# A change to a kernel

A Trainium2 kernel in raw Bass. Each change is traced through the code before it is run; then its result is given, and at the end why.

## The inputs

The reference program's inputs, by name, type and shape:

~~~text
x: float32 [6250, 128]
src: int32 [200000]
dst: int32 [200000]
edge_attr_64: float32 [200000, 64]
L0_gnn_W_e: float32 [64, 128]
L0_gnn_b_e: float32 [128]
L0_gnn_eps: float32 [1]
L0_gnn_W1: float32 [128, 256]
L0_gnn_b1: float32 [256]
L0_gnn_gamma: float32 [256]
L0_gnn_beta: float32 [256]
L0_gnn_W2: float32 [256, 128]
L0_gnn_b2: float32 [128]
L1_gnn_W0: float32 [128, 128]
L1_gnn_b0: float32 [128]
L1_gnn_W1: float32 [128, 128]
L1_gnn_b1: float32 [128]
L1_gnn_W2: float32 [128, 128]
L1_gnn_b2: float32 [128]
~~~

## The kernel

This version passes the check below. Parts that the changes do not touch are left out, as marked.

~~~python
from contextlib import ExitStack
import concourse.bass as bass
from concourse import mybir
F32 = mybir.dt.float32
F32R = mybir.dt.float32r
BF16 = mybir.dt.bfloat16
F16 = mybir.dt.float16
U8 = mybir.dt.uint8
U16 = mybir.dt.uint16
I32 = mybir.dt.int32
ALU = mybir.AluOpType
ACT = mybir.ActivationFunctionType
AX_X = mybir.AxisListType.X
P = 128
J = 8
GE = P * J
W = 72
R = 4
D = 20
DP = D // 4
HP = 4
HQ = HP // 2
ROWP = HP + 2
XB = 5
RB = 24
LB = 4
RE = 2
RING = 5
BEHIND = 2
ENDS = "DAPDADAPDADAP"
# ... lines 31 to 34 left out
PC = 7
CB = 25
BY_DVE = 4
WIDE = 2
# ... lines 39 to 44 left out
DIAG_AT = 16
# ... lines 46 to 49 left out
def build(nc, E, x_flat, x_rows, x_cols, src_slots, src_chunks, dst_rows, dst_slots, dst_chunks, edge_cols, we_rows, be_row, par_cols,
          w1_rows, w2_rows, wg_rows, b2_row, out):
    N, F = out.shape
    FE = edge_cols.shape[1] // 2
    H = w1_rows.shape[1]
    NT = cdiv(N, P)
    NP = NT * P
    NL = N - (NT - 1) * P
# ... lines 58 to 64 left out
    CH = G * J
    NCHK = cdiv(E, P)
    HC = NT * DP
    HB = NT * D
    NBLK = cdiv(N, D)
    LOOPS = NBLK * D
    NPR = cdiv(E, 2 * P)
    PIECES = NT // PC
    NCB = cdiv(NBLK, CB)
    LASTC = N - CB * D * (NCB - 1)
    NB = cdiv(N, 512)
    NB4 = cdiv(NT, 4)
# ... lines 77 to 80 left out
    x1s = nc.dram_tensor("x1_spill", (NP, F), F32)
# ... lines 82 to 84 left out
    with ExitStack() as ctx:
        def sb(name, shape, dt=F32):
            return ctx.enter_context(nc.sbuf_tensor(name, shape, dt))
        def sem(name):
            return ctx.enter_context(nc.semaphore(name))
        def here():
            return cdiv(nc.sbuf_base, 32) * 32
        ones = sb("ones", [P, P])
        ones_b = sb("ones_b", [P, P], BF16)
        ident = sb("ident", [P, P])
# ... lines 95 to 97 left out
        tiny = sb("tiny", [P, 1])
# ... lines 99 to 101 left out
        be = sb("be", [P, 2, F])
# ... lines 103 to 110 left out
        flag = sb("flag", [P, 4])
        sums = sb("sums", [1, 1])
        flag_i = sb("flag_i", [1, 2], I32)
# ... lines 114 to 116 left out
        stats = sb("stats", [P, NT, 6])
        stat2 = sb("stat2", [P, 2, NB, 6])
        mv = sb("mv", [P, NT, 2])
        rstd = sb("rstd", [P, NT])
        shift = sb("shift", [P, NT])
# ... lines 122 to 140 left out
        scale = sb("scale", [P, CH])
# ... lines 142 to 145 left out
        dead_end = nc.sbuf_base
        acc_at = here()
        acc = sb("acc", [P, 2, NA])
        z_at = here()
        z = sb("z", [P, 2, NP])
        hT = z[:, 0, :]
        dinv_r = acc[:, 1, 0:NP]
# ... lines 153 to 158 stand in the diff
        dst_c = zf[:, 3072:3072 + CH].bitcast(I32)
        src_c = zf[:, 4640:4640 + CH].bitcast(I32)
# ... lines 161 to 181 left out
        rowt_at = cdiv(wide_at + WIDE * PC * CB * D * 4, 32) * 32
        halves_at = rowt_at + 2 * 2 * 2048
        halves = nc.alloc_sbuf_tensor_at("halves", [P, 2, NT, F], F32R, offset=halves_at)
        rowt = nc.alloc_sbuf_tensor_at("rowt", [P, 2, 512], F32, offset=rowt_at)
        cut = nc.alloc_sbuf_tensor_at("cut", [P, 2, 512], F32, offset=rowt_at + 4096)
        wide = nc.alloc_sbuf_tensor_at("wide", [P, WIDE, PC, CB * D], F32R, offset=wide_at)
# ... lines 188 to 193 stand in the diff
        psS = ctx.enter_context(nc.psum_tensor("psS", [P, 512], F32))
        psT0 = psA[:, 4, :]
        psE = [psE0, psA[:, 0:2, :].rearrange("p b (a e) -> p (b a) e", e=P)]
        psT = [psT0, psA[:, 2, :]]
        ring = psA[:, :, :].rearrange("p b n -> p (b n)")
        win = psS[:, 0:2 * W].rearrange("p (a w) -> p a w", a=2)
# ... lines 200 to 214 left out
        step = sem("step")
# ... lines 216 to 250 left out
        o_ok = sem("o_ok")
        x1_ok = sem("x1_ok")
        x1_out = sem("x1_out")
        x1_back = sem("x1_back")
# ... lines 255 to 263 left out
        var_ok = sem("var_ok")
        dev_ok = sem("dev_ok")
# ... lines 266 to 269 left out
        over_ok = sem("over_ok")
        over_mm = sem("over_mm")
        flag_ok = sem("flag_ok")
        a_in = [sem(f"a_in{k}") for k in range(2)]
        looped = sem("looped")
        wide_ve = sem("wide_ve")
        wide_act = sem("wide_act")
# ... lines 277 to 281 left out
        d_taken = sem("d_taken")
        d_split = sem("d_split")
        d_out = sem("d_out")
        d_h = sem("d_h")
        f_mm = sem("f_mm")
        f_ok = sem("f_ok")
        fa_ok = sem("fa_ok")
# ... lines 289 to 294 stand in the diff
        SPE = [mybir.EngineType.SP]
        ACTE = [mybir.EngineType.Activation]
        PEE = [mybir.EngineType.PE]
# ... lines 298 to 307 left out
        def either(eng, engines, k, general_path):
            eng.wait_ge(flag_ok, k + 1)
            general = number(engines, flag_i[0:1, k:k + 1], 0, 1)
# ... lines 311 to 313 left out
                apart(eng)
        def size(g):
# ... lines 316 to 321 stand in the diff
            return sum(not alone(k) for k in range(q + 1))
        def ready_after(c):
            return min((PC * c + PC - 1) // 4 + 1, NB4 - 1)
        def blocks_in(b):
            return min(CB, NBLK - CB * b)
        def widen(q, b, t0, t1):
            nb = blocks_in(b)
            to = wide[:, q % WIDE, t0:t1, 0:nb * D].rearrange("p a (k d) -> p a k d", d=D // 2)
            c = q % PIECES
            fro = of_sources(b_slot(q), 0, nb, PC * c + t0, PC * c + t1).rearrange("p k (a d) -> p a k d", d=D // 2)
            return to, fro
        def of_sources(slot, k0, k1, t0, t1):
# ... lines 334 to 339 stand in the diff
            sp.dma_start(eaT[:, g % RE, :, :], edge_cols[g, :, :, :]).then_inc(ea_in[g % RE], 16)
        sem_s = {n: sem("s_" + n) for n in ("idx", "dst", "rel", "zero", "cols", "agg0", "stage", "ea", "rows", "prod",
                                              "sum", "msg", "relk", "hot", "mm", "done")}
        sem_g = {n: sem("g_" + n) for n in ("idx", "dst", "rel", "turn0", "h0", "hw", "row", "table", "self", "acc0", "stage", "rows",
                                              "relk", "hot", "mm", "done", "scaled", "h")}
# ... lines 345 to 357 left out
            act.wait_ge(sems["done"], at * KW + g * KW + 1)
# ... lines 359 to 366 left out
        def edge_columns(pe, slot, n):
            for half in range(2):
                pe.matmul(psE0[0:n, 4 * half:4 * half + 4, :].rearrange("p j f -> p (j f)"), ones_b[:, 0:n],
                          edge_bias[:, :, :].rearrange("p j f -> p (j f)"), start=True, stop=True)
                for q in range(2 * half, 2 * half + 2):
                    mm = pe.matmul(psE0[0:n, 2 * q:2 * q + 2, :].rearrange("p j f -> p (j f)"), eaT[:, slot, q, 0:n], we[:, :],
                                   start=False, stop=True, skip_group_check=True)
            return mm
        def general_window_mm(pe, sems, at, g, n, degrees):
            with pe.Fori(0, KW) as k:
                pe.wait_ge(sems["hot"], at * KW + g * KW + k + 1)
                pe.wait_ge(sems["done"], at * KW + g * KW + k + 1)
                for j in range(J):
                    mm = pe.matmul(psS[:, 0:W], g_rows[0:n, j, :], onehot[0:n, 0, j, :], start=(j == 0), stop=(j == J - 1))
                if degrees:
                    high = onehot[0:n, 0, :, :].bitcast(BF16).rearrange("p j (w h) -> p j w h", h=2)
                    for j in range(J):
                        mm = pe.matmul(psS[:, W:2 * W], ones_b[0:n, :], high[:, j, :, 1], start=(j == 0), stop=(j == J - 1))
                mm.then_inc(sems["mm"], 1)
# ... lines 386 to 394 left out
                ve.wait_ge(sems["mm"], at * KW + g * KW + k + 1)
# ... lines 396 to 399 left out
                ve.tensor_tensor(to, part, to, ALU.add).then_inc(sems["done"], 1)
# ... lines 401 to 405 left out
                sp.wait_ge(sem_s["done"], g * KW + 1)
# ... lines 407 to 409 left out
            sp.wait_ge(sem_s["done"], G * KW + 1)
# ... lines 411 to 426 left out
            pe.wait_ge(sem_s["done"], G * KW + 1)
        def general_sum_ve(ve):
# ... lines 429 to 433 left out
            ve.tensor_scalar(acc[:, 0, 0:NP], acc[:, 0, 0:NP], one_eps[:, 0:1], None, ALU.mult).then_inc(sem_s["agg0"], 1)
# ... lines 435 to 437 left out
            ve.engine_nop().then_inc(sem_s["done"], 1)
            ve.engine_nop().then_inc(sem_s["relk"], 1)
            def body(g, n):
# ... lines 441 to 443 left out
                ve.wait_ge(sem_s["done"], g * KW + 1)
                general_window_add(ve, sem_s, 0, g, n, True)
            general_groups(ve, body)
# ... lines 447 to 452 stand in the diff
                    sp.wait_ge(sem_g["row"], lay * NB4 + (b + 1))
# ... lines 454 to 463 stand in the diff
                act.wait_ge(sem_g["acc0"], lay * NB + NB)
                general_groups(act, lambda g, n: general_stage(act, sem_g, lay * G, g, n))
                for b in range(NB):
                    n = min(512, NP - 512 * b)
                    act.wait_ge(sem_g["scaled"], lay * NB + (b + 1))
# ... lines 469 to 474 stand in the diff
                n = min(8, NT - 8 * b)
                if b >= 2:
                    pe.wait_ge(sem_g["h0"], b - 1)
                for t in range(n):
                    mm = pe.transpose(psE[b % 2][:, t, :], x1b[:, 8 * b + t, :], ident[:, :])
                mm.then_inc(sem_g["turn0"], 1)
            pe.wait_ge(sem_g["h0"], NB8)
            for lay in range(3):
                if lay > 0:
                    pe.wait_ge(sem_g["h"], lay * NB)
                for b in range(NB4):
# ... lines 486 to 488 left out
                    for t in range(n):
                        mm = pe.matmul(psT[b % 2][:, P * t:P * t + P], hT[:, P * (4 * b + t):P * (4 * b + t) + P],
                                       wg[:, lay, :], start=True, stop=True)
                    mm.then_inc(sem_g["hw"], 1)
                for b in range(NB):
# ... lines 494 to 496 left out
                    mm = pe.matmul(psE[b % 2][:, 0:4, :].rearrange("p a e -> p (a e)")[:, 0:n], wg[:, lay, :],
                                   hT[:, 512 * b:512 * b + n], start=True, stop=True)
                    mm.then_inc(sem_g["self"], 1)
                def body(g, n):
                    pe.wait_ge(sem_g["rows"], 16 * J * (lay * G) + 16 * J * g + 16 * J)
                    apart(pe)
# ... lines 503 to 508 stand in the diff
            ve.tensor_copy(rel[0:TP, GF, :], g_dst[0:TP, GF, :]).then_inc(sem_g["rel"], 1)
            for b in range(NB8):
                n = min(8, NT - 8 * b)
                ve.wait_ge(sem_g["turn0"], b + 1)
                ve.tensor_copy(hT[:, 1024 * b:1024 * b + P * n], psE[b % 2][:, 0:n, :].rearrange("p a e -> p (a e)")
                               ).then_inc(sem_g["h0"], 1)
            ve.wait_ge(sem_g["rel"], 2)
            ve.engine_nop().then_inc(sem_g["done"], 1)
            ve.engine_nop().then_inc(sem_g["relk"], 1)
            for lay in range(3):
# ... lines 519 to 526 left out
                for b in range(NB):
                    n = min(512, NP - 512 * b)
                    ve.wait_ge(sem_g["self"], lay * NB + (b + 1))
                    ve.tensor_tensor(acc[:, 0, 512 * b:512 * b + n], psE[b % 2][:, 0:4, :].rearrange("p a e -> p (a e)")[:, 0:n],
                                     dinv_r[:, 512 * b:512 * b + n], ALU.mult).then_inc(sem_g["acc0"], 1)
# ... lines 532 to 534 left out
                ve.wait_ge(sem_g["done"], (lay + 1) * G * KW + 1)
                for b in range(NB):
                    n = min(512, NP - 512 * b)
# ... lines 538 to 543 stand in the diff
            sp.dma_start(idx[:, :, :], src_slots[:, :, :]).then_inc(idx_in, 16)
            for g in range(RE):
# ... lines 546 to 561 left out
            for s in range(G + 1):
                if s + RE < G:
                    load_ea(sp, s + RE)
                if s >= 1:
                    at = numbers(SPE, tab[2:3, HQ * (s - 1):HQ * s], 0, NBLK + 6)
# ... lines 567 to 576 left out
            for lay in range(3):
                for b in range(NCB):
# ... lines 579 to 581 left out
                    elif lay == 0 and b == 1:
                        for r in range(NB4):
                            n = min(4, NT - 4 * r)
                            sp.wait_ge(x1_ok, r + 1)
                            sp.dma_start(x1s[4 * r * P:(4 * r + n) * P, :].rearrange("(t p) f -> p t f", p=P),
                                         xn[:, 4 * r:4 * r + n, :]).then_inc(x1_out, 16)
                        sp.wait_ge(o_mm, NB4)
                    if q >= 2 * PIECES:
                        sp.wait_ge(wide_ve, shares_ve(q - PIECES - 1))
# ... lines 591 to 609 stand in the diff
                    allow_small_or_imprecise_dtypes=True).then_inc(const_ok, 1)
            gp.iota(iota_r[:, :, 0:2 * HC // ODD], [[2 * HC // ODD, ODD], [1, 2 * HC // ODD]], base=0, channel_multiplier=0,
                    allow_small_or_imprecise_dtypes=True).then_inc(const_ok, 1)
            gp.iota(pid[:, :], [[1, 1]], base=0, channel_multiplier=1,
                    allow_small_or_imprecise_dtypes=True).then_inc(const_ok, 1)
            gp.iota(iota_w[:, :], [[1, W]], base=0, channel_multiplier=0,
# ... lines 616 to 618 left out
            gp.memset(ones[:, :], 1.0).then_inc(const_ok, 1)
            gp.memset(ones_b[:, :], 1.0).then_inc(const_ok, 1)
            gp.memset(tiny[:, :], 1e-5).then_inc(const_ok, 1)
            gp.memset(csum[:, :, :], 0.0).then_inc(const_ok, 1)
            gp.wait_ge(idx_in, 16)
            for g in range(G):
                if g == 2:
                    gp.memset(acc[:, 1, :], 0.0).then_inc(deg0_ok, 1)
                    gp.memset(acc[:, 0, NP:NA], 0.0).then_inc(deg0_ok, 1)
                if g >= R:
                    gp.wait_ge(win_mm, g - R + 1)
                for j in range(J):
                    gp.indirect_dma_start(gath[0:size(g), g % R, j, :], None, x_flat[:, :],
                                          bass.IndirectOffsetOnAxis(ap=idx[0:size(g), g, j:j + 1], axis=0)
                                          ).then_inc(rows_in[g % R], 16)
            either(gp, POOLE, 0, general_sum_pool)
            for b in range(NB4):
                n = min(4, NT - 4 * b)
                gp.wait_ge(ln_inv, b + 1)
# ... lines 638 to 650 stand in the diff
            act.dma_start(be[:, 0, :], be_row.partition_broadcast(P)).then_inc(be_in, 16)
            act.dma_start(we[:, :], we_rows[:, :]).then_inc(we_in, 16)
# ... lines 653 to 677 left out
            def low_hots(s):
                if s >= LB:
                    act.wait_ge(chunk_mm, HQ * (s - LB + 1))
                for q in range(J):
                    ins = act.activation(lows[:, s % LB, q, :], iota_c[:, 0:P], ACT.Abs, bias=low2[:, J * s + q:J * s + q + 1], scale=-1.0)
# ... lines 683 to 689 left out
            for s in range(G):
                at = numbers(ACTE, tab[1:2, HQ * s:HQ * s + HQ], 0, (RING - 1) * 512)
# ... lines 692 to 709 left out
            def rectified_bn(b):
                n = min(512, N - 512 * b)
                for h in range(2):
                    act.activation(z[:, h, 512 * b:512 * b + n], z[:, h, 512 * b:512 * b + n], ACT.Relu,
                                   bias=bn[:, h, 3:4], scale=bn[:, h, 2:3]).then_inc(y_ok, 1)
# ... lines 715 to 719 left out
            for b in range(NB4 + 1):
# ... lines 721 to 724 left out
                if b == 6:
                    act.wait_ge(col_mm, 1)
                    act.activation(dinv_c[:, :], psS[:, 0:NT], ACT.Sqrt, bias=1.0).then_inc(dev_c, 1)
            def root_of_degrees(b):
                n = CB * D if b < NCB - 1 else LASTC
                part = dinv_r[:, CB * D * b:CB * D * b + n]
                act.activation(part, part, ACT.Sqrt, bias=1.0).then_inc(dev_r, 1)
            def widen_act(q, b):
                act.wait_ge(looped, q // PIECES + 1)
# ... lines 734 to 737 left out
                to, fro = widen(q, b, 0 if alone(q) else BY_DVE, PC)
                if q < NCB * PIECES:
# ... lines 740 to 745 stand in the diff
                if b == 0 and lay == 0:
                    act.wait_ge(x1_out, 16 * NB4)
                elif b == 0:
                    act.wait_ge(wide_used2, lay * NCB * PIECES)
                act.activation(halves[:, 0, 4 * b:4 * b + n, :], cut[:, b % 2, 0:P * n].rearrange("p (a e) -> p a e", a=n),
                               ACT.Copy).then_inc(d_high, 1)
            def relu_out(lay, b):
                n = CB * D if b < NCB - 1 else LASTC
                act.wait_ge(d_out, lay * NCB + (b + 1))
                act.activation(hT[:, CB * D * b:CB * D * b + n], rowt[:, b % 2, 0:n], ACT.Relu, bias=bg[:, lay:lay + 1]
                               ).then_inc(d_h, 1)
            for lay in range(3):
# ... lines 758 to 760 left out
                for g in range(NB4):
                    high_half(lay, g)
                    for c in range(PIECES - WIDE):
                        if ready_after(c) == g:
                            widen_act(unit(lay, 0, c + WIDE), 0)
                if lay == 0:
                    root_of_degrees(0)
                for b in range(1, NCB):
                    for c in range(PIECES):
# ... lines 770 to 791 stand in the diff
                pe.wait_ge(ea_in[g % RE], 16 * (g // RE + 1))
                if g >= 1:
                    pe.wait_ge(sum_ok, g)
                edge_columns(pe, g % RE, size(g)).then_inc(edge_mm, 1)
            def window(s):
# ... lines 797 to 801 left out
                if s == FLAG_STEP:
                    pe.wait_ge(bad_ok, 1)
                    pe.transpose(psS[0:1, 2 * P:3 * P], flag[:, 1:2], ident[:, :]).then_inc(over_mm, 1)
# ... lines 805 to 808 left out
            def chunk_pair(p, even_at, odd_at, clear_at):
# ... lines 810 to 818 left out
                for k in (2 * p, 2 * p + 1):
                    for half, at in enumerate((even_at, odd_at)):
                        mm = pe.matmul(ring[:, HC * half:][:, bass.ds(at, HC)], lows[:, (k // J) % LB, k % J, :], hot[:, k % RB, HC * half:HC * half + HC],
# ... lines 822 to 825 left out
            for t in range(2):
                mm = pe.matmul(psS[:, P * t:P * t + P], ones[:, :], diag[:, t, :], start=True, stop=True)
# ... lines 828 to 834 left out
            for s in range(G):
                row = 3 * HP * s
                at = numbers(PEE, tab[0:1, row:row + 3 * HP], 0, (RING - 1) * 512)
# ... lines 838 to 846 left out
            for b in range(NB):
# ... lines 848 to 850 left out
                for h in range(2):
                    mm = pe.matmul(psE[b % 2][:, 4 * h:4 * h + 4, :].rearrange("p a e -> p (a e)")[:, 0:n],
                                   w1[:, P * h:P * h + P], acc[:, 0, 512 * b:512 * b + n], start=True, stop=True)
                mm.then_inc(mlp_mm, 1)
            def second_product(b):
# ... lines 856 to 859 left out
                for t in range(4 * b, 4 * b + n):
                    m = min(P, N - P * t)
                    for h in range(2):
                        mm = pe.matmul(psT[b % 2][0:m, P * (t % 4):P * (t % 4) + P], z[:, h, P * t:P * t + m],
                                       w2[:, h, :], start=(h == 0), stop=(h == 1))
                mm.then_inc(o_mm, 1)
            def turned_rows(b):
# ... lines 867 to 870 left out
                for t in range(n):
                    mm = pe.transpose(psE[b % 2][:, t, :], xn[:, 4 * b + t, :], ident[:, :])
                mm.then_inc(t_mm, 1)
            for b in range(NB4 + 3):
                if b == 4:
                    pe.wait_ge(deg_in, 16)
                    pe.transpose(psS[:, 0:NT], degt[:, :], ident[0:NT, 0:NT]).then_inc(col_mm, 1)
# ... lines 878 to 883 left out
            def rows_times_weights(lay, b):
                n = min(4, NT - 4 * b)
                if lay > 0:
                    pe.wait_ge(d_h, (lay - 1) * NCB + min((512 * b + P * n - 1) // (CB * D), NCB - 1) + 1)
                if b >= 2:
                    pe.wait_ge(d_taken, lay * NB4 + (b - 1))
                for t in range(n):
# ... lines 891 to 896 stand in the diff
                for b in range(NCB):
                    n = CB * D if b < NCB - 1 else LASTC
                    if b >= 2:
# ... lines 900 to 905 stand in the diff
                            if alone(q):
                                if a == 0:
                                    pe.wait_ge(wide_act, q + 1)
                            elif a == 0:
                                pe.wait_ge(wide_ve, shares_ve(q))
                            elif a == BY_DVE:
                                pe.wait_ge(wide_act, q + 1)
                            if b == 0 and t % 4 == 0:
                                if t // 4 + 3 < NB4:
                                    rows_times_weights(lay, t // 4 + 3)
                                pe.wait_ge(d_split, lay * NB4 + (t // 4 + 1))
                                pe.wait_ge(d_high, lay * NB4 + (t // 4 + 1))
                            for half in range(2):
                                mm = pe.matmul(dest[:, 0:n], halves[:, half, t, :], wide[:, q % WIDE, a, 0:n],
                                               start=(t == 0 and half == 0), stop=True,
                                               skip_group_check=not (t == 0 and half == 0))
# ... lines 922 to 941 stand in the diff
            def link(ins):
                ins.then_inc(step, 1)
                steps[0] += 1
                ve.wait_ge(step, steps[0])
            ve.wait_ge(const_ok, N_CONST)
            link(ve.tensor_scalar(ident[:, :], iota_c[:, 0:P], pid[:, 0:1], None, ALU.is_equal))
            ve.tensor_scalar(diagonal[:, :], iota_c[:, 0:DIAG], pid[:, 0:1], float(DIAG_AT), ALU.subtract, ALU.is_equal
# ... lines 949 to 1080 left out
            for s in range(G):
                at = base_of(s)
# ... lines 1083 to 1101 left out
                if s == 8:
                    ve.wait_ge(x_in, 16)
                    ve.wait_ge(par_in, 16 * N_PAR)
                    for t0, t1, m in ((0, NT - 1, P), (NT - 1, NT, NL)):
                        ins = ve.tensor_tensor(xn[0:m, t0:t1, :], xn[0:m, t0:t1, :],
# ... lines 1107 to 1114 left out
            ve.engine_nop().then_inc(flag_ok, 1)
            either(ve, DVEE, 0, general_sum_ve)
            for b in range(NB):
                n = min(512, N - 512 * b)
                ve.wait_ge(z_ok, 2 * (b + 1))
                for h in range(2):
                    ve.bn_stats(stat2[:, h, b, :], z[:, h, 512 * b:512 * b + n]).then_inc(step, 1)
                    steps[0] += 1
            ve.wait_ge(step, steps[0])
            for h in range(2):
                ve.bn_aggr(bn[:, h, 0:2], stat2[:, h, :, :].rearrange("p b s -> p (b s)")).then_inc(bn_ok, 1)
            ve.wait_ge(root_ok, 2)
            for h in range(2):
                link(ve.reciprocal(bn[:, h, 2:3], bn[:, h, 2:3]))
                link(ve.tensor_tensor(bn[:, h, 2:3], bn[:, h, 2:3], cols[:, 2 + h:3 + h], ALU.mult))
# ... lines 1130 to 1153 stand in the diff
                part = xn[0:m, 4 * b:4 * b + n, :]
                ve.wait_ge(o_mm, b + 1)
                ve.tensor_tensor(part, psT[b % 2][0:m, 0:P * n].rearrange("p (a e) -> p a e", a=n), part, ALU.add
                                 ).then_inc(o_ok, 1)
                ve.wait_ge(o_ok, b + 1)
                for t in range(4 * b, 4 * b + n):
                    ve.bn_stats(stats[:, t, :], xn[:, t, :]).then_inc(ln_stat, 1)
                ve.wait_ge(ln_stat, 4 * b + n)
                for t in range(4 * b, 4 * b + n):
                    ins = ve.bn_aggr(mv[:, t, :], stats[:, t, :])
                ins.then_inc(ln_var, 1)
            def inverse(b):
                n = min(4, NT - 4 * b)
                ve.wait_ge(ln_dev, b + 1)
                ve.reciprocal(rstd[:, 4 * b:4 * b + n], rstd[:, 4 * b:4 * b + n]).then_inc(ln_ok, 1)
# ... lines 1169 to 1202 left out
            def add_self_loops(load):
# ... lines 1204 to 1207 left out
                for t in range(lo // P, cdiv(hi, P)):
                    k0, k1 = max(lo, P * t) // D, cdiv(min(hi, P * t + P), D)
                    part = of_sources(load % 2, k0 - CB * b, k1 - CB * b, t, t + 1)
                    at = DIAG_AT + D * k0 - P * t
                    ins = ve.tensor_tensor(part, diagonal[:, at:at + D * (k1 - k0)].rearrange("p (k d) -> p k d", d=D // 2), part, ALU.add)
                ins.then_inc(looped, 1)
            def low_half(lay, b):
# ... lines 1215 to 1217 left out
                if lay > 0 and b == 0:
                    ve.wait_ge(d_h, lay * NCB)
                if lay == 0 and b == 0:
                    ve.wait_ge(x1_out, 16 * NB4)
                ve.tensor_tensor(row.rearrange("p (a e) -> p a e", a=n), psT[b % 2][:, 0:P * n].rearrange("p (a e) -> p a e", a=n),
                                 dinv_c[:, 4 * b:4 * b + n].unsqueeze(2).to_broadcast([P, n, F]), ALU.mult
                                 ).then_inc(d_taken, 1)
                ve.wait_ge(d_taken, lay * NB4 + (b + 1))
# ... lines 1226 to 1230 left out
                if lay > 0 and b == 0:
                    ve.wait_ge(wide_used2, lay * NCB * PIECES)
# ... lines 1233 to 1238 stand in the diff
                    ve.wait_ge(inv_r, b + 1)
                ve.wait_ge(wide_used2, unit(lay, b, PIECES))
                if b >= 2:
                    ve.wait_ge(d_h, lay * NCB + (b - 1))
                ve.tensor_tensor(rowt[:, b % 2, 0:n], psE[b % 2][:, 0:4, :].rearrange("p a e -> p (a e)")[:, 0:n],
                                 dinv_r[:, CB * D * b:CB * D * b + n], ALU.mult).then_inc(d_out, 1)
            for lay in range(3):
# ... lines 1246 to 1251 left out
                ve.wait_ge(d_split, lay * NB4 + NB4)
                add_self_loops(lay * NCB + 1)
                if lay == 0:
                    inverse_root(0)
                for b in range(1, NCB):
                    for c in range(PIECES):
                        widen_ve(unit(lay, b, c), b)
                        if lay == 0 and c == min(4, PIECES - 1):
# ... lines 1260 to 1265 stand in the diff
                    for c in range(WIDE):
                        widen_ve(unit(lay + 1, 0, c), 0)
                scale_out(lay, NCB - 1)
                if lay == 0:
# ... lines 1270 to 1290 stand in the diff
    from concourse.bass_utils import run_bass_kernel_spmd
    nc = bacc.Bacc("TRN2", target_bir_lowering=False, num_devices=1)
# ... lines 1293 to 1296 left out
    groups, tiles = cdiv(e, GE), cdiv(n, P)
# ... lines 1298 to 1324 left out
    build(nc, E=e, out=out, **args)
    ran = run_bass_kernel_spmd(nc, [arrays], core_ids=[0])
    return ran.results[0]["out_0"]
~~~

## The check

Each version is built for the chip and then run in the instruction-level simulator with its race detector on. The run must end, and the outputs must be finite and agree with the reference within bounds. A version can fail by a data race, a semaphore race, a deadlock, NaN or inf, wrong values, a read of memory that it has not written, or a refusal by the build. The simulator fills memory that was never written with NaN and refuses most reads of bytes that still belong to an earlier tile.

## Change 1, to the kernel above

~~~diff
--- before.py
+++ after.py
@@ -153,6 +153,7 @@
         zf = z[:, :, :].rearrange("p a n -> p (a n)")
         gath = work[:, 0:R * J * F].rearrange("p (r j f) -> p r j f", r=R, j=J)
         eaT = work[:, 4096:4096 + RE * HP * P].rearrange("p (r j e) -> p r j e", r=RE, j=HP)
+        onehot_at = here()
         onehot = sb("onehot", [P, 2, J, W])
         held = sb("held", [P, 2, W])
         dst_r = zf[:, 0:4 * ROWP * P].rearrange("p (t c e) -> p t c e", t=2, c=ROWP).bitcast(I32)
@@ -188,6 +189,9 @@
         counts = [nc.alloc_sbuf_tensor_at(f"counts{i}", [P, CB, HB], U8, offset=at)
                   for i, at in enumerate((acc_at, z_at + NP * 4))]
         x1b = z[:, 1, :].rearrange("p (t f) -> p t f", t=NT)
+        ends_at = (onehot_at, onehot_at + 4 * F * 4, halves_at + 2 * NT * F * 4)
+        last_rows = [nc.alloc_sbuf_tensor_at(f"last_rows{i}", [P, 4, F], F32, offset=at) for i, at in enumerate(ends_at)]
+        assert 2 * 4 * F * 4 <= 2 * J * W * 4 and ends_at[2] + 4 * F * 4 <= dead_end
         assert halves_at + 2 * NT * F * 4 <= dead_end and CB * HB <= NP * 4
         psE0 = ctx.enter_context(nc.psum_tensor("psE0", [P, J, P], F32))
         psA = ctx.enter_context(nc.psum_tensor("psA", [P, 5, 512], F32))
@@ -289,6 +293,19 @@
         fp_ok = sem("fp_ok")
         move_ok = sem("move_ok")
         out_in = sem("out_in")
+        g_stat = sem("g_stat")
+        g_mean = sem("g_mean")
+        g_inv = sem("g_inv")
+        e_in = [sem(f"e_in{i}") for i in range(3)]
+        e_mm = sem("e_mm")
+        e_sum = sem("e_sum")
+        e_stat = sem("e_stat")
+        e_var = sem("e_var")
+        e_dev = sem("e_dev")
+        e_inv = sem("e_inv")
+        e_move = sem("e_move")
+        e_ok = sem("e_ok")
+        e_out = [sem(f"e_out{i}") for i in range(3)]
         N_CONST = 9
         N_PAR = 4
         POOLE = [mybir.EngineType.Pool]
@@ -316,6 +333,8 @@
             return P if g < GF else TP
         def unit(lay, b, c):
             return (lay * NCB + b) * PIECES + c
+        def tiles_of(b):
+            return [t for t in range(NT) if min((P * t + P - 1) // (CB * D), NCB - 1) == b]
         def alone(q):
             return WIDE <= q % (NCB * PIECES) < PIECES
         def shares_ve(q):
@@ -334,6 +353,14 @@
             return counts[slot][:, k0:k1, :].rearrange("p k (h n) -> p (k h) n", h=2)[:, :, t0 * (D // 2):t1 * (D // 2)]
         def b_slot(q):
             return (q // PIECES) % 2
+        def store_rows(sp, b):
+            tiles = tiles_of(b)
+            sp.wait_ge(e_ok, b + 1)
+            whole = [t for t in tiles if t < NT - 1]
+            sp.dma_start(out[whole[0] * P:(whole[-1] + 1) * P, :].rearrange("(t p) f -> p t f", p=P),
+                         last_rows[b % 3][:, 0:len(whole), :]).then_inc(e_out[b % 3], 16)
+            if tiles[-1] == NT - 1:
+                sp.dma_start(out[(NT - 1) * P:N, :], last_rows[b % 3][0:NL, len(tiles) - 1, :]).then_inc(e_out[b % 3], 16)
         def load_ea(sp, g):
             if g >= RE:
                 sp.wait_ge(edge_mm, g - RE + 1)
@@ -447,6 +474,9 @@
             ve.wait_ge(sem_s["done"], G * KW + 1)
         def general_layers_sp(sp):
             general_index_loads(sp, sem_g, True)
+            sp.wait_ge(wide_ve, shares_ve(unit(2, NCB - 1, PIECES - 1)))
+            sp.wait_ge(wide_act, unit(2, NCB - 1, PIECES))
+            sp.dma_start(x1b[:, :, :], x1s[:, :].rearrange("(t p) f -> p t f", p=P)).then_inc(x1_back, 16)
             for lay in range(3):
                 for b in range(NB4):
                     n = min(4, NT - 4 * b)
@@ -454,10 +484,25 @@
                     sp.dma_start(hws[4 * b * P:(4 * b + n) * P, :].rearrange("(t p) f -> p t f", p=P),
                                  xn[:, 4 * b:4 * b + n, :]).then_inc(sem_g["table"], 16)
             sp.wait_ge(sem_g["table"], 48 * NB4)
+            for b in range(NB4):
+                n = min(4, NT - 4 * b)
+                sp.wait_ge({"D": f_ok, "A": fa_ok, "P": fp_ok}[ENDS[b]], ENDS[:b + 1].count(ENDS[b]))
+                if b < NB4 - 1:
+                    sp.dma_start(out[4 * b * P:4 * (b + 1) * P, :].rearrange("(t p) f -> p t f", p=P),
+                                 x1b[:, 4 * b:4 * b + n, :]).then_inc(out_in, 16)
+                else:
+                    sp.dma_start(out[(NT - 1) * P:N, :], x1b[0:NL, NT - 1, :]).then_inc(out_in, 16)
+            sp.wait_ge(out_in, 16 * NB4)
         def general_layers_pool(gp):
             for lay in range(3):
                 gp.wait_ge(sem_g["table"], (lay + 1) * (16 * NB4))
                 general_groups(gp, lambda g, n: general_gather(gp, sem_g, hws[:, :], lay * G, g, n))
+            gp.wait_ge(move_ok, 1)
+            for b in range(NB4):
+                if ENDS[b] == "P":
+                    for t in range(4 * b, min(4 * b + 4, NT)):
+                        ins = gp.tensor_scalar(x1b[:, t, :], x1b[:, t, :], rstd[:, t:t + 1], shift[:, t:t + 1], ALU.mult, ALU.add)
+                    ins.then_inc(fp_ok, 1)
         def general_layers_act(act):
             act.wait_ge(sem_g["idx"], 16)
             for lay in range(3):
@@ -469,6 +514,14 @@
                     act.activation(hT[:, 512 * b:512 * b + n], acc[:, 0, 512 * b:512 * b + n], ACT.Relu,
                                    bias=bg[:, lay:lay + 1]).then_inc(sem_g["h"], 1)
                 act.wait_ge(sem_g["h"], lay * NB + NB)
+            act.wait_ge(var_ok, 1)
+            act.activation(rstd[:, :], mv[:, :, 1], ACT.Sqrt, bias=tiny[:, 0:1]).then_inc(dev_ok, 1)
+            act.wait_ge(move_ok, 1)
+            for b in range(NB4):
+                if ENDS[b] == "A":
+                    for t in range(4 * b, min(4 * b + 4, NT)):
+                        ins = act.activation(x1b[:, t, :], x1b[:, t, :], ACT.Identity, bias=shift[:, t:t + 1], scale=rstd[:, t:t + 1])
+                    ins.then_inc(fa_ok, 1)
         def general_layers_pe(pe):
             pe.wait_ge(x1_back, 16)
             for b in range(NB8):
@@ -503,6 +556,14 @@
                     general_window_mm(pe, sem_g, lay * G, g, n, False)
                 general_groups(pe, body)
             pe.wait_ge(sem_g["h"], 3 * NB)
+            for b in range(NB4):
+                n = min(4, NT - 4 * b)
+                if b >= 2:
+                    pe.wait_ge(o_ok, NB4 + b - 1)
+                for t in range(n):
+                    mm = pe.transpose(psT[b % 2][:, P * t:P * t + P], hT[:, P * (4 * b + t):P * (4 * b + t) + P],
+                                      ident[:, :])
+                mm.then_inc(f_mm, 1)
         def general_layers_ve(ve):
             ve.wait_ge(sem_g["dst"], 16)
             ve.tensor_copy(rel[:, 0:GF, :], g_dst[:, 0:GF, :]).then_inc(sem_g["rel"], 1)
@@ -538,6 +599,29 @@
                     ve.tensor_tensor(acc[:, 0, 512 * b:512 * b + n], acc[:, 0, 512 * b:512 * b + n],
                                      dinv_r[:, 512 * b:512 * b + n], ALU.mult).then_inc(sem_g["scaled"], 1)
                 ve.wait_ge(sem_g["h"], lay * NB + NB)
+            ve.wait_ge(x1_back, 16)
+            for b in range(NB4):
+                n = min(4, NT - 4 * b)
+                ve.wait_ge(f_mm, b + 1)
+                ve.tensor_tensor(x1b[:, 4 * b:4 * b + n, :], psT[b % 2][:, 0:P * n].rearrange("p (a e) -> p a e", a=n),
+                                 x1b[:, 4 * b:4 * b + n, :], ALU.add).then_inc(o_ok, 1)
+            ve.wait_ge(o_ok, 2 * NB4)
+            for t in range(NT):
+                ve.bn_stats(stats[:, t, :], x1b[:, t, :]).then_inc(g_stat, 1)
+            for t in range(NT):
+                ve.wait_ge(g_stat, NT)
+                ve.bn_aggr(mv[:, t, :], stats[:, t, :]).then_inc(g_mean, 1)
+            ve.wait_ge(g_mean, NT)
+            ve.engine_nop().then_inc(var_ok, 1)
+            ve.wait_ge(dev_ok, 1)
+            ve.reciprocal(rstd[:, :], rstd[:, :]).then_inc(g_inv, 1)
+            ve.wait_ge(g_inv, 1)
+            ve.scalar_tensor_tensor(shift[:, :], mv[:, :, 0], -1.0, rstd[:, :], ALU.mult, ALU.mult).then_inc(move_ok, 1)
+            for b in range(NB4):
+                if ENDS[b] == "D":
+                    for t in range(4 * b, min(4 * b + 4, NT)):
+                        ins = ve.tensor_scalar(x1b[:, t, :], x1b[:, t, :], mv[:, t, 0:1], rstd[:, t:t + 1], ALU.subtract, ALU.mult)
+                    ins.then_inc(f_ok, 1)
         block = ctx.enter_context(nc.Block())
         @block.sync
         def _(sp):
@@ -591,19 +675,13 @@
                         sp.wait_ge(wide_act, q - PIECES)
                     nb = blocks_in(b)
                     sp.dma_start(counts[b_slot(q)][:, 0:nb, :], adj[:, CB * b + 2:CB * b + 2 + nb, :]).then_inc(a_in[b_slot(q)], 16)
-            sp.wait_ge(wide_ve, shares_ve(unit(2, NCB - 2, PIECES - 1)))
-            sp.wait_ge(wide_act, unit(2, NCB - 1, 0))
-            sp.dma_start(x1b[:, :, :], x1s[:, :].rearrange("(t p) f -> p t f", p=P)).then_inc(x1_back, 16)
+                    if lay == 2 and b >= 3:
+                        store_rows(sp, b - 3)
+            for b in range(NCB - 3, NCB):
+                store_rows(sp, b)
+            for i in range(3):
+                sp.wait_ge(e_out[i], 16 * ((NCB + 2 - i) // 3) + 16 * (i == (NCB - 1) % 3))
             either(sp, SPE, 1, general_layers_sp)
-            for b in range(NB4):
-                n = min(4, NT - 4 * b)
-                sp.wait_ge({"D": f_ok, "A": fa_ok, "P": fp_ok}[ENDS[b]], ENDS[:b + 1].count(ENDS[b]))
-                if b < NB4 - 1:
-                    sp.dma_start(out[4 * b * P:4 * (b + 1) * P, :].rearrange("(t p) f -> p t f", p=P),
-                                 x1b[:, 4 * b:4 * b + n, :]).then_inc(out_in, 16)
-                else:
-                    sp.dma_start(out[(NT - 1) * P:N, :], x1b[0:NL, NT - 1, :]).then_inc(out_in, 16)
-            sp.wait_ge(out_in, 16 * NB4)
         @block.gpsimd
         def _(gp):
             gp.iota(iota_c[:, :], [[1, 2 * HC]], base=0, channel_multiplier=0,
@@ -638,13 +716,25 @@
                 for t in range(4 * b, 4 * b + n):
                     ins = gp.tensor_scalar(xn[:, t, :], xn[:, t, :], rstd[:, t:t + 1], shift[:, t:t + 1], ALU.mult, ALU.add)
                 ins.then_inc(x1_ok, 1)
+            gp.wait_ge(x1_out, 16 * NB4)
+            gp.wait_ge(d_split, 3 * NB4)
+            def load_rows(b):
+                tiles = tiles_of(b)
+                if b >= 3:
+                    gp.wait_ge(e_out[b % 3], 16 * (b // 3))
+                gp.dma_start(last_rows[b % 3][:, 0:len(tiles), :],
+                             x1s[tiles[0] * P:(tiles[-1] + 1) * P, :].rearrange("(t p) f -> p t f", p=P)).then_inc(e_in[b % 3], 16)
+            load_rows(0)
+            load_rows(1)
+            for b in range(NCB):
+                if b + 2 < NCB:
+                    load_rows(b + 2)
+                gp.wait_ge(e_inv, b + 1)
+                for i, t in enumerate(tiles_of(b)):
+                    ins = gp.tensor_scalar(last_rows[b % 3][:, i, :], last_rows[b % 3][:, i, :], rstd[:, t:t + 1], shift[:, t:t + 1],
+                                           ALU.mult, ALU.add)
+                ins.then_inc(e_ok, 1)
             either(gp, POOLE, 1, general_layers_pool)
-            gp.wait_ge(move_ok, 1)
-            for b in range(NB4):
-                if ENDS[b] == "P":
-                    for t in range(4 * b, min(4 * b + 4, NT)):
-                        ins = gp.tensor_scalar(x1b[:, t, :], x1b[:, t, :], rstd[:, t:t + 1], shift[:, t:t + 1], ALU.mult, ALU.add)
-                    ins.then_inc(fp_ok, 1)
         @block.scalar
         def _(act):
             act.dma_start(dst_r[:, :, :, :].rearrange("p t c e -> p t (c e)"), dst_rows[:, :, :]).then_inc(dst_in, 16)
@@ -740,6 +830,11 @@
                     act.activation(to, fro, ACT.Copy, accum_out=csum[:, 1, q:q + 1]).then_inc(wide_act, 1)
                 else:
                     act.activation(to, fro, ACT.Copy).then_inc(wide_act, 1)
+            def last_deviation(b):
+                tiles = tiles_of(b)
+                act.wait_ge(e_var, b + 1)
+                act.activation(rstd[:, tiles[0]:tiles[-1] + 1], mv[:, tiles[0]:tiles[-1] + 1, 1], ACT.Sqrt, bias=tiny[:, 0:1]
+                               ).then_inc(e_dev, 1)
             def high_half(lay, b):
                 n = min(4, NT - 4 * b)
                 act.wait_ge(d_cut, lay * NB4 + b + 1)
@@ -770,22 +865,18 @@
                         widen_act(unit(lay, b, c), b)
                         if lay == 0 and c == min(3, PIECES - 1):
                             root_of_degrees(b)
+                        if lay == 2 and b >= 2 and c == 1:
+                            last_deviation(b - 2)
                         if c == min(2, PIECES - 1):
                             relu_out(lay, b - 1)
                 if lay < 2:
                     for c in range(WIDE):
                         widen_act(unit(lay + 1, 0, c), 0)
                 relu_out(lay, NCB - 1)
+            last_deviation(NCB - 2)
+            last_deviation(NCB - 1)
             act.wait_ge(d_h, 3 * NCB)
             either(act, ACTE, 1, general_layers_act)
-            act.wait_ge(var_ok, 1)
-            act.activation(rstd[:, :], mv[:, :, 1], ACT.Sqrt, bias=tiny[:, 0:1]).then_inc(dev_ok, 1)
-            act.wait_ge(move_ok, 1)
-            for b in range(NB4):
-                if ENDS[b] == "A":
-                    for t in range(4 * b, min(4 * b + 4, NT)):
-                        ins = act.activation(x1b[:, t, :], x1b[:, t, :], ACT.Identity, bias=shift[:, t:t + 1], scale=rstd[:, t:t + 1])
-                    ins.then_inc(fa_ok, 1)
         @block.tensor
         def _(pe):
             def edge_product(g):
@@ -891,6 +982,15 @@
                     mm = pe.matmul(psT[b % 2][:, P * t:P * t + P], hT[:, P * (4 * b + t):P * (4 * b + t) + P],
                                    wg[:, lay, :], start=True, stop=True)
                 mm.then_inc(d_hw, 1)
+            def last_turn(b):
+                pe.wait_ge(d_h, 2 * NCB + b + 1)
+                if b == 0:
+                    pe.wait_ge(d_taken, 3 * NB4)
+                if b >= 2:
+                    pe.wait_ge(e_sum, b - 1)
+                for i, t in enumerate(tiles_of(b)):
+                    mm = pe.transpose(psT[b % 2][:, P * i:P * i + P], hT[:, P * t:P * t + P], ident[:, :])
+                mm.then_inc(e_mm, 1)
             for lay in range(3):
                 for b in range(3):
                     rows_times_weights(lay, b)
@@ -900,6 +1000,12 @@
                         pe.wait_ge(d_out, lay * NCB + (b - 1))
                     dest = psE[b % 2][:, 0:4, :].rearrange("p a e -> p (a e)")
                     for c in range(PIECES):
+                        if lay == 2 and b == 1 and c == 1:
+                            pe.wait_ge(over_ok, 1)
+                            pe.matmul(psS[:, 0:1], ones[:, :], flag[:, 2:3], start=True, stop=True)
+                            pe.transpose(psA[0:1, 3, 0:P], flag[:, 0:1], ident[:, :]).then_inc(over_mm, 1)
+                        if lay == 2 and b >= 1 and c == PIECES - 2:
+                            last_turn(b - 1)
                         q = unit(lay, b, c)
                         for a in range(PC):
                             t = PC * c + a
@@ -922,20 +1028,9 @@
                             if a == BY_DVE - 1:
                                 mm.then_inc(wide_used, 1)
                         mm.then_inc(wide_used2, 1)
-            pe.wait_ge(over_ok, 1)
-            pe.wait_ge(d_taken, 3 * NB4)
-            pe.matmul(psS[:, 0:1], ones[:, :], flag[:, 2:3], start=True, stop=True)
-            pe.transpose(psT0[0:1, 0:P], flag[:, 0:1], ident[:, :]).then_inc(over_mm, 1)
-            pe.wait_ge(d_h, 3 * NCB)
+            last_turn(NCB - 1)
+            pe.wait_ge(e_sum, NCB)
             either(pe, PEE, 1, general_layers_pe)
-            for b in range(NB4):
-                n = min(4, NT - 4 * b)
-                if b >= 2:
-                    pe.wait_ge(o_ok, NB4 + b - 1)
-                for t in range(n):
-                    mm = pe.transpose(psT[b % 2][:, P * t:P * t + P], hT[:, P * (4 * b + t):P * (4 * b + t) + P],
-                                      ident[:, :])
-                mm.then_inc(f_mm, 1)
         @block.vector
         def _(ve):
             steps = [0]
@@ -1130,24 +1225,6 @@
                 link(ve.tensor_tensor(bn[:, h, 3:4], bn[:, h, 0:1], bn[:, h, 2:3], ALU.mult))
                 link(ve.tensor_tensor(bn[:, h, 3:4], cols[:, 4 + h:5 + h], bn[:, h, 3:4], ALU.subtract))
             ve.engine_nop().then_inc(bn_ok, 1)
-            def normalise(turn_, rows_, done):
-                for t in range(NT):
-                    ve.bn_stats(stats[:, t, :], rows_[:, t, :]).then_inc(step, 1)
-                for t in range(NT):
-                    ve.wait_ge(step, steps[0] + NT)
-                    ve.bn_aggr(mv[:, t, :], stats[:, t, :]).then_inc(step, 1)
-                steps[0] += 2 * NT
-                ve.wait_ge(step, steps[0])
-                ve.engine_nop().then_inc(var_ok, 1)
-                ve.wait_ge(dev_ok, turn_ + 1)
-                link(ve.reciprocal(rstd[:, :], rstd[:, :]))
-                ve.scalar_tensor_tensor(shift[:, :], mv[:, :, 0], -1.0, rstd[:, :], ALU.mult, ALU.mult).then_inc(move_ok, 1)
-                for b in range(NB4):
-                    if ENDS[b] == "D":
-                        for t in range(4 * b, min(4 * b + 4, NT)):
-                            ins = ve.tensor_scalar(rows_[:, t, :], rows_[:, t, :], mv[:, t, 0:1], rstd[:, t:t + 1], ALU.subtract,
-                                                   ALU.mult)
-                        ins.then_inc(done, 1)
             def residual_and_moments(b):
                 n = min(4, NT - 4 * b)
                 m = P if b < NB4 - 1 else NL
@@ -1233,6 +1310,26 @@
                 ve.tensor_tensor(halves[:, 1, 4 * b:4 * b + n, :], row.rearrange("p (a e) -> p a e", a=n),
                                  cut[:, b % 2, 0:P * n].rearrange("p (a e) -> p a e", a=n), ALU.subtract
                                  ).then_inc(d_split, 1)
+            def last_sums(b):
+                tiles = tiles_of(b)
+                n = len(tiles)
+                ve.wait_ge(e_mm, b + 1)
+                ve.wait_ge(e_in[b % 3], 16 * (b // 3 + 1))
+                ve.tensor_tensor(last_rows[b % 3][:, 0:n, :], psT[b % 2][:, 0:P * n].rearrange("p (a e) -> p a e", a=n),
+                                 last_rows[b % 3][:, 0:n, :], ALU.add).then_inc(e_sum, 1)
+                ve.wait_ge(e_sum, b + 1)
+                for i, t in enumerate(tiles):
+                    ve.bn_stats(stats[:, t, :], last_rows[b % 3][:, i, :]).then_inc(e_stat, 1)
+                ve.wait_ge(e_stat, tiles[-1] + 1)
+                for t in tiles:
+                    ins = ve.bn_aggr(mv[:, t, :], stats[:, t, :])
+                ins.then_inc(e_var, 1)
+            def last_inverse(b):
+                tiles = slice(tiles_of(b)[0], tiles_of(b)[-1] + 1)
+                ve.wait_ge(e_dev, b + 1)
+                ve.reciprocal(rstd[:, tiles], rstd[:, tiles]).then_inc(e_move, 1)
+                ve.wait_ge(e_move, b + 1)
+                ve.scalar_tensor_tensor(shift[:, tiles], mv[:, tiles, 0], -1.0, rstd[:, tiles], ALU.mult, ALU.mult).then_inc(e_inv, 1)
             def scale_out(lay, b):
                 n = CB * D if b < NCB - 1 else LASTC
                 if lay == 0:
@@ -1260,6 +1357,16 @@
                             inverse_root(b)
                         if c == 1:
                             scale_out(lay, b - 1)
+                        if lay == 2 and b >= 2 and c == 2:
+                            last_inverse(b - 2)
+                        if lay == 2 and b == 1 and c == 3:
+                            ve.wait_ge(over_mm, 2)
+                            link(ve.tensor_reduce(flag[0:1, 3:4], psA[0:1, 3, 0:P], AX_X, ALU.max))
+                            link(ve.tensor_scalar(sums[:, :], psS[0:1, 0:1], float(E + LOOPS), None, ALU.not_equal))
+                            link(ve.tensor_tensor(flag[0:1, 3:4], flag[0:1, 3:4], sums[:, 0:1], ALU.add))
+                            ve.tensor_scalar(flag_i[0:1, 1:2], flag[0:1, 3:4], 0.0, None, ALU.is_gt).then_inc(flag_ok, 1)
+                        if lay == 2 and c == PIECES - 1:
+                            last_sums(b - 1)
                         if c == min(5, PIECES - 1) and lay * NCB + b + 1 < 3 * NCB:
                             add_self_loops(lay * NCB + b + 1)
                 if lay < 2:
@@ -1270,21 +1377,11 @@
                     ve.wait_ge(wide_act, NCB * PIECES)
                     ve.wait_ge(wide_ve, shares_ve(NCB * PIECES - 1))
                     ve.tensor_reduce(flag[:, 2:3], csum[:, :, :].rearrange("p e q -> p (e q)"), AX_X, ALU.add).then_inc(over_ok, 1)
-            ve.wait_ge(over_mm, 2)
-            link(ve.tensor_reduce(flag[0:1, 3:4], psT0[0:1, 0:P], AX_X, ALU.max))
-            link(ve.tensor_scalar(sums[:, :], psS[0:1, 0:1], float(E + LOOPS), None, ALU.not_equal))
-            link(ve.tensor_tensor(flag[0:1, 3:4], flag[0:1, 3:4], sums[:, 0:1], ALU.add))
-            ve.tensor_scalar(flag_i[0:1, 1:2], flag[0:1, 3:4], 0.0, None, ALU.is_gt).then_inc(flag_ok, 1)
+            last_sums(NCB - 1)
+            last_inverse(NCB - 2)
+            last_inverse(NCB - 1)
             ve.wait_ge(d_h, 3 * NCB)
             either(ve, DVEE, 1, general_layers_ve)
-            ve.wait_ge(x1_back, 16)
-            for b in range(NB4):
-                n = min(4, NT - 4 * b)
-                ve.wait_ge(f_mm, b + 1)
-                ve.tensor_tensor(x1b[:, 4 * b:4 * b + n, :], psT[b % 2][:, 0:P * n].rearrange("p (a e) -> p a e", a=n),
-                                 x1b[:, 4 * b:4 * b + n, :], ALU.add).then_inc(o_ok, 1)
-            ve.wait_ge(o_ok, 2 * NB4)
-            normalise(0, x1b, f_ok)
 def kernel(**inputs):
     import numpy as np
     import concourse.bacc as bacc
~~~

### Trace

**Step 1. Hunks in order.**
- Layout: `onehot_at`, and three `last_rows` buffers [P,4,F] placed over `onehot` (two) and after `halves` (one), with an assert.
- Semaphores: 17 new ones (`g_*`, `e_*`).
- Helpers: `tiles_of` and `store_rows`.
- General layers on each engine: they receive the old final phase (x1b reload, transposes, sums, normalisation, stores).
- SP: `store_rows` inside layer 2; the x1b reload and old stores leave the main path.
- Pool: `load_rows` and a normalise loop.
- ACT: `last_deviation`.
- PE: `last_turn`; the flag products move to layer 2, block 1, one into `psA` bank 3 instead of `psT0`.
- DVE: `normalise` goes; `last_sums`, `last_inverse` and the flag arithmetic enter layer 2.

**Step 2. Sizes.** `ENDS` has 13 letters, so NB4=13. With PC=7 and 49 tiles, NT=49, PIECES=7, NP=6272 and CB*D=500. N lies in 6145..6272, so NCB=13. Does `tiles_of` ever give more than 4 tiles? Tile ends 127, 255, 383 give block 0 = {0,1,2}. 511..895 give block 1 = {3..6}. Later blocks are {7..10}, {11..14}, and so on to {35..38}. Block 10 = {39,40,41} (ends 5119, 5247, 5375), since 5503 falls in block 11 = {42..45}. Block 12 = {46,47,48}. At most 4 tiles is 512 columns, exactly one PSUM bank and one `last_rows` buffer.

**Step 3. Does `hT` hold a block's tiles?** `pe.wait_ge(d_h, 2 * NCB + b + 1)` for b=0 wants 27, meaning columns 0..499 are written; tile 2 ends at 383. For b=1, tile 3 spans 384..511 and `d_h` 28 covers 0..999. For b=12, `d_h` is 39. Tile 48's columns beyond N are the ones that `rows_times_weights` and the old final transpose read too. Their writer is in omitted lines, but the access is not new.

**Step 4. Placement of `last_rows`.** `onehot` takes 2*8*72*4 = 4608 bytes and two buffers need 4096, which fits. `here()` rounds exactly as for `acc` and `z`. Is `onehot` still in use in layer 2? Its printed users are window products and the general paths. Pool loads only after `gp.wait_ge(d_split, 3 * NB4)`, behind DVE's and PE's third-layer work. The third buffer starts at the end of `halves`. Possible tenants there are `xn` or setup buffers; `high_half` waits `x1_out` before overwriting `halves`, and Pool waits `x1_out` 208 as well. Whether the new assert holds depends on omitted `wide_at` and on omitted allocations; no printed line contradicts it.

**Step 5. PSUM.** `psT` is banks 4 and 2 of `psA`, `psE[1]` is banks 0 and 1, `psE0` is separate. Bank 3 is otherwise the ring's, finished before the layers. `last_turn(0)` waits `d_taken` 39, so the last weight product has been read. `last_turn(b)` waits `e_sum` b-1, the reader of block b-2 in the same bank: b=2 waits 1, b=12 waits 11. DVE reads bank 3 and `psS` after `over_mm` 2; one increment comes from FLAG_STEP and one from the new transpose. The `psS` product precedes that transpose, and the Trainium skill's TensorE page says MATMULs start and complete in program order, so its lack of an increment is harmless. Neither write touches the bank of the open `dest` group, so its written-bits survive. The sum has one PSUM input and one SBUF input, legal on VectorE.

**Step 6. Could PE, ACT and DVE lock?** Take layer 2, block b. PE at c=5 has consumed pieces 0..4, so with WIDE=2 pieces up to 6 may be widened. It waits `d_h` 26+b. ACT gives that after piece 2, given `scale_out` from DVE after piece 1. Both are reachable. DVE after widening piece 6 waits `e_mm` b, which PE gave before its c=5 product. PE's c=5 and 6 then find their pieces ready. ACT's `last_deviation(b-2)` at c=1 waits `e_var` b-1, issued by DVE at c=6 of block b-1, whose PE transpose needed `relu_out(b-2)` in ACT's block b-1. DVE's `last_inverse(b-2)` at c=2 follows ACT's c=1. Block 1: only the flag waits, `last_turn(0)` and `last_sums(0)`. After the loops ACT has done `relu_out(2,12)` first, so `last_sums(12)` gets `e_mm` 13, then the deviations and inverses of 11 and 12 follow. No cycle.

**Step 7. SP against Pool.** SP issues count load (2,b), then `store_rows(b-3)`. At b=3 it waits `e_ok` 1, which needs `last_inverse(0)` in DVE's block 2; counts for blocks 2 and 3 are already issued, so `add_self_loops` for block 3 is fed. At b=12, `store_rows(9)` needs DVE's block 11. Pool: `load_rows(3)` waits `e_out[0]` 16, block 0's store. DVE needs that data only at block 4, c=6, while store 0 follows count load 3. `load_rows(12)` waits 64: blocks 0, 3, 6, 9. The chain advances throughout.

**Step 8. DMA counts.** Final waits: i=0 gives 16*5+16=96 (five blocks plus the extra last-tile store); i=1 gives 64 (1,4,7,10); i=2 gives 64 (2,5,8,11). `e_in[b % 3]` at 16*(b//3+1) has one load in flight per slot, since the next load needs the slot's store. This respects the Trainium skill's DMA warning about two in-flight transfers sharing a semaphore: only block 12 has two, and the wait is for their full sum. `x1s` rows to 6272 equal NP; stores end at N through NL.

**Step 9. Statistics buffers.** Is `rstd` overwritten while Pool still reads the first norm's values? Pool's reads end in `x1_ok`, SP turns that into `x1_out`, and DVE waits 208 in `low_half` before any `e_var`. Block slices of `rstd`, `shift` and `mv` are disjoint. `e_stat` at tiles[-1]+1 counts 3, 7, 11, up to 49. In-place Pool work follows `e_inv`, after DVE's sum and statistics. `e_ok` on the last Pool instruction covers earlier ones, as each core works in order on its own partitions.

**Step 10. Flag and general path.** `flag_ok` reaches 2 from the moved arithmetic, linked through `step`; `over_ok` comes from layer 0. In the general layers, could an engine entering early overwrite `onehot`? DVE waits `sem_g["dst"]`, ACT `idx`, PE `x1_back`, Pool `table`, all fed by SP, which enters after all `e_out`. `var_ok`, `dev_ok` and `move_ok` are each first used there with target 1, and `o_ok` continues from NB4. The x1b load waits for the last widening, so `counts[1]` is free.

**Step 11. Weighing.** No fault was found. The riskiest new access is the Pool queue's load into `last_rows` over `onehot` and past `halves`; `gp.wait_ge(x1_out, 16 * NB4)` with `gp.wait_ge(d_split, 3 * NB4)` closes it for printed users, and `gp.wait_ge(e_out[b % 3], 16 * (b // 3))` closes its reuse. The residual risks are an unseen tenant of the third buffer and its assert. The forecast is a pass.

Verdict before the run: it passes the check (chance of passing: 86 in 100).

### Result

The version passed the check.

## Why change 1 passed

A near version failed with a semaphore race:

~~~text
SemaphoreRace: DVE (I-56126) waits for semaphore $202 e_in >= 16, which can be met by Pool (I-8770) (incremented it to 16) and also by Pool (I-8772) (incremented it to 48): on hardware the wait may pass after either.
~~~

From that version to this one:

~~~diff
--- before.py
+++ after.py
@@ -297,5 +297,5 @@
         g_mean = sem("g_mean")
         g_inv = sem("g_inv")
-        e_in = sem("e_in")
+        e_in = [sem(f"e_in{i}") for i in range(3)]
         e_mm = sem("e_mm")
         e_sum = sem("e_sum")
@@ -306,5 +306,5 @@
         e_move = sem("e_move")
         e_ok = sem("e_ok")
-        e_out = sem("e_out")
+        e_out = [sem(f"e_out{i}") for i in range(3)]
         N_CONST = 9
         N_PAR = 4
@@ -359,7 +359,7 @@
             whole = [t for t in tiles if t < NT - 1]
             sp.dma_start(out[whole[0] * P:(whole[-1] + 1) * P, :].rearrange("(t p) f -> p t f", p=P),
-                         last_rows[b % 3][:, 0:len(whole), :]).then_inc(e_out, 16)
+                         last_rows[b % 3][:, 0:len(whole), :]).then_inc(e_out[b % 3], 16)
             if tiles[-1] == NT - 1:
-                sp.dma_start(out[(NT - 1) * P:N, :], last_rows[b % 3][0:NL, len(tiles) - 1, :]).then_inc(e_out, 16)
+                sp.dma_start(out[(NT - 1) * P:N, :], last_rows[b % 3][0:NL, len(tiles) - 1, :]).then_inc(e_out[b % 3], 16)
         def load_ea(sp, g):
             if g >= RE:
@@ -680,5 +680,6 @@
             for b in range(NCB - 3, NCB):
                 store_rows(sp, b)
-            sp.wait_ge(e_out, 16 * (NCB + 1))
+            for i in range(3):
+                sp.wait_ge(e_out[i], 16 * ((NCB + 2 - i) // 3) + 16 * (i == (NCB - 1) % 3))
             either(sp, SPE, 1, general_layers_sp)
         @block.gpsimd
@@ -721,7 +722,7 @@
                 tiles = tiles_of(b)
                 if b >= 3:
-                    gp.wait_ge(e_out, 16 * (b - 2))
+                    gp.wait_ge(e_out[b % 3], 16 * (b // 3))
                 gp.dma_start(last_rows[b % 3][:, 0:len(tiles), :],
-                             x1s[tiles[0] * P:(tiles[-1] + 1) * P, :].rearrange("(t p) f -> p t f", p=P)).then_inc(e_in, 16)
+                             x1s[tiles[0] * P:(tiles[-1] + 1) * P, :].rearrange("(t p) f -> p t f", p=P)).then_inc(e_in[b % 3], 16)
             load_rows(0)
             load_rows(1)
@@ -1314,5 +1315,5 @@
                 n = len(tiles)
                 ve.wait_ge(e_mm, b + 1)
-                ve.wait_ge(e_in, 16 * (b + 1))
+                ve.wait_ge(e_in[b % 3], 16 * (b // 3 + 1))
                 ve.tensor_tensor(last_rows[b % 3][:, 0:n, :], psT[b % 2][:, 0:P * n].rearrange("p (a e) -> p a e", a=n),
                                  last_rows[b % 3][:, 0:n, :], ALU.add).then_inc(e_sum, 1)
~~~

The easiest place to break was the prefetch of the residual rows. Pool runs `load_rows(0)`, `load_rows(1)` and then `load_rows(2)` before its first `gp.wait_ge(e_inv, b + 1)`, so three loads are in flight together.

In the near version all three incremented one `e_in`, and `last_sums(0)` waited for 16. The message says that this wait can be met by Pool (I-8770), at 16, and also by Pool (I-8772), at 48. These are likely the loads of blocks 0 and 2. DVE could then add into `last_rows[0]` before its rows landed.

This version pairs `.then_inc(e_in[b % 3], 16)` with `ve.wait_ge(e_in[b % 3], 16 * (b // 3 + 1))`. Loads 0, 1 and 2 use three semaphores. Load 3 returns to the first only after `gp.wait_ge(e_out[b % 3], 16 * (b // 3))`, and block 0's store follows its sum. One load per semaphore is then in flight.

The deciding rule is in the message, and the Trainium skill's DMA page gives it too: engines finish independently, so an in-flight slot needs its own semaphore where a wait counts only some of the transfers in flight. `e_out` was shared too, but each store that a wait did not count was ordered after that wait, because Pool gives the store's `e_ok` only after it; the message does not name it, and a version with only that sharing is not run.

The trace in hindsight. The forecast was right. Step 8 decided it: one load in flight per slot, final counts 96, 64 and 64, which recount correctly, as do the tile lists of step 2 and the 64 for `load_rows(12)` in step 7.

Step 4 overstates one point: "behind DVE's and PE's third-layer work". `d_split` reaches 39 when the thirteen `halves` splits of that layer are done; blocks 1 to 12 still remain.

Steps 3 and 4 rested on left-out lines: tile 48's columns beyond N, and the tenants and assert of the third buffer. The pass settles the assert and shows no conflict at these places in the simulator. It settles nothing about the chip.

To carry over. When a change prefetches DMA loads into rotating buffers, count how many are issued before the first wait that holds the issuer back. If a wait counts only some of them, check that each buffer has its own completion semaphore. Check also that a buffer's next load waits for that buffer's previous store.
